# A change to a kernel

A Trainium2 kernel in Tile for eight cores. Each change is traced through the code before it is run; then its result is given, and at the end why.

## The kernel

This version passes the check below.

~~~python
import concourse.tile as tile
import concourse.bass as bass
from concourse import mybir
BF = mybir.dt.bfloat16
F32 = mybir.dt.float32
ALU = mybir.AluOpType
ACT = mybir.ActivationFunctionType
ET = mybir.EngineType
NB = 4
S = 512
D = 256
EPS = 1e-5
def input_shard_spec():
    m = ("core_a", "core_b", "hbm")
    return {"L0_attn_x": (m, None, None), "L0_c": (m, None)}
def kernel(tc, ins, outs):
    nc = tc.nc
    K = Kern(tc, ins, outs)
    K.run()
def bc(ap, shape, axis):
    return ap.unsqueeze(axis).to_broadcast(shape)
class Kern:
    def __init__(self, tc, ins, outs):
        self.tc, self.nc, self.ins, self.out = tc, tc.nc, ins, outs[0]
    def run(self):
        tc = self.tc
        with tc.sbuf_pool(name="w", bufs=1) as self.w, \
                tc.sbuf_pool(name="s", bufs=2) as self.s, \
                tc.tile_pool(name="dr", bufs=2, space=bass.MemoryType.DRAM) as self.dr, \
                tc.psum_pool(name="pg", bufs=2) as self.pg, \
                tc.psum_pool(name="psc", bufs=2) as self.psc, \
                tc.psum_pool(name="py", bufs=1) as self.py:
            with tc.block(schedule_with_timeline_sim=True):
                self.body()
    def gen(self, shape, dt=F32):
        return self.pg.tile(shape, dt, name="gen", tag="gen")
    def st(self, name, shape, dt=BF, bufs=None):
        return self.s.tile(shape, dt, name=name, tag=name, bufs=bufs) if bufs else self.s.tile(shape, dt, name=name, tag=name)
    def wt(self, name, shape, dt=BF):
        return self.w.tile(shape, dt, name=name, tag=name)
    def setup_loads(self):
        nc, I = self.nc, self.ins
        ld = nc.sync.dma_start
        lg = nc.gpsimd.dma_start
        la = nc.scalar.dma_start
        self.xt = [self.wt(f"x{b}", [128, 4, D]) for b in range(NB)]
        x = I["L0_attn_x"]
        def ldx(eng, b):
            eng(out=self.xt[b][:], in_=x[b, :, :].rearrange("(t p) d -> p t d", p=128))
        ldx(ld, 0)
        self.c_nat = self.wt("c_nat", [4, D])
        la(out=self.c_nat[:], in_=I["L0_c"][:, :])
        self.wmod = self.s.tile([128, 2, 6 * D], BF, name="wmod", tag="every", bufs=1)
        la(out=self.wmod[:], in_=I["L0_wmod"][:, :].rearrange("(k p) n -> p k n", p=128))
        self.NV = 98
        self.vst = self.wt("vst", [128, self.NV])
        self.voff = {}
        off = 0
        def vec(name, key, n):
            nonlocal off
            self.voff[name] = (off, n)
            sl = self.vst[:, off:off + n]
            v = I[key]
            if len(v.shape) == 1:
                src = v[:].rearrange("(k p) -> p k", p=128)
            else:
                src = v[:, :].rearrange("(k p) m -> p k m", p=128)
                sl = sl.rearrange("p (k m) -> p k m", m=v.shape[1])
            with nc.allow_non_contiguous_dma(reason="vectors"):
                lg(out=sl, in_=src)
            off += n
        vec("ln1w", "L0_attn_ln1_w", 2)
        vec("ln1b", "L0_attn_ln1_b", 2)
        self.convb_w = self.s.tile([128, 512, 4], BF, name="convbw", tag="gT", bufs=1)
        ld(out=self.convb_w[:].rearrange("p d j -> p (d j)"),
           in_=I["L0_attn_conv_w"][:, :].flatten().partition_broadcast(128))
        self.inw = self.wt("inw", [128, 2, 1024])
        ld(out=self.inw[:], in_=I["L0_attn_in_proj_w"][:, :].rearrange("(k p) n -> p k n", p=128))
        vec("convb", "L0_attn_conv_b", 4)
        vec("dtb", "L0_attn_dt_b", 4)
        vec("Alog", "L0_attn_A_log", 64)
        vec("Dp", "L0_attn_D_param", 4)
        self.xpw = self.wt("xpw", [128, 4, 48])
        ld(out=self.xpw[:], in_=I["L0_attn_x_proj_w"][:, :].rearrange("(k p) n -> p k n", p=128))
        self.dtw = self.wt("dtw", [16, 512])
        ld(out=self.dtw[:], in_=I["L0_attn_dt_w"][:, :])
        def wload(name, key, kt, n, eng):
            t = self.wt(name, [128, kt, n])
            eng(out=t[:], in_=I[key][:, :].rearrange("(k p) n -> p k n", p=128))
            return t
        self.qw = wload("qw", "L0_attn_q_w", 2, D, ld)
        self.kw = wload("kw", "L0_attn_k_w", 2, D, ld)
        self.vw = wload("vw", "L0_attn_v_w", 2, D, ld)
        vec("qb", "L0_attn_q_b", 2)
        vec("kb", "L0_attn_k_b", 2)
        vec("vb", "L0_attn_v_b", 2)
        vec("ln2w", "L0_attn_ln2_w", 2)
        vec("ln2b", "L0_attn_ln2_b", 2)
        vec("b1", "L0_attn_ffn_b1", 8)
        assert off == self.NV, off
        for b in range(1, NB):
            ldx(ld, b)
        self.ow = wload("ow", "L0_attn_o_w", 2, D, ld)
        self.sow = wload("sow", "L0_attn_ssm_out_w", 4, D, ld)
        self.mixb = self.wt("mixb", [128, D])
        ld(out=self.mixb[:], in_=I["L0_attn_mix_weight"][:].partition_broadcast(128))
        self.rows = self.wt("rows", [128, 3, D])
        ld(out=self.rows[:, 0, :], in_=I["L0_attn_o_b"][:].partition_broadcast(128))
        ld(out=self.rows[:, 1, :], in_=I["L0_attn_ffn_b2"][:].partition_broadcast(128))
        ld(out=self.rows[:, 2, :], in_=I["L0_ffn_base_b"][:].partition_broadcast(128))
        self.w1 = wload("w1", "L0_attn_ffn_w1", 2, 1024, ld)
        self.w2 = wload("w2", "L0_attn_ffn_w2", 8, D, ld)
        self.bw_nat = wload("bwn", "L0_ffn_base_w", 2, D, ld)
        self.rw_nat = self.wt("rwn", [8, D])
        ld(out=self.rw_nat[:], in_=I["L0_ffn_router_w"][:, :])
        self.rbb = self.wt("rbb", [128, 8])
        ld(out=self.rbb[:], in_=I["L0_ffn_router_b"][:].partition_broadcast(128))
        self.moew = self.wt("moew", [128, 2, 384])
        with nc.allow_non_contiguous_dma(reason="lora"):
            for k in range(2):
                ld(out=self.moew[:, k, 256:384].rearrange("p (e r) -> p e r", r=16),
                   in_=I["L0_ffn_lora_A"][:, k * 128:(k + 1) * 128, :].rearrange("e p r -> p e r"))
        self.lbw = self.wt("lbw", [128, D])
        ld(out=self.lbw[:], in_=I["L0_ffn_lora_B"][:, :, :].rearrange("e r o -> (e r) o"))
    def v(self, name, i=0):
        o, n = self.voff[name]
        return self.vf[:, o + i:o + i + 1]
    def setup_early(self):
        nc = self.nc
        self.ident = self.wt("ident", [128, 128])
        nc.gpsimd.memset(self.ident[:], 1.0)
        nc.gpsimd.affine_select(self.ident[:], self.ident[:], pattern=[[1, 128]], compare_op=ALU.is_equal,
                                fill=0.0, base=0, channel_multiplier=-1)
        self.mhalf = self.wt("mhalf", [128, 4], F32)
        nc.gpsimd.memset(self.mhalf[:], -0.5)
        self.setup_loads()
        cs = self.wt("cs", [4, D])
        nc.scalar.activation(cs[:], self.c_nat[:], ACT.Silu)
        ps = self.gen([128, 2, 4], BF)
        for k in range(2):
            nc.tensor.transpose(ps[:, k, :], cs[:, k * 128:(k + 1) * 128], self.ident[0:4, 0:4])
        self.scT = self.wt("scT", [128, 2, 4])
        nc.vector.tensor_copy(self.scT[:], ps[:])
        self.scB = self.s.tile([128, 2, 4, 128], BF, name="scB", tag="x3", bufs=1)
        nc.vector.tensor_copy(self.scB[:], bc(self.scT[:], [128, 2, 4, 128], 3))
        self.mod = {k: self.wt("mod_" + k, [128, NB, D]) for k in ("sa", "ca", "ga", "gb")}
        for b in range(NB):
            self.mod_bc(b, 0, [("sa", 0), ("ca", 1)])
    def mod_bc(self, b, col, names):
        nc = self.nc
        ps = self.gen([128, 512])
        for i, (nm, j) in enumerate(names):
            for k in range(2):
                nc.tensor.matmul(ps[:, i * D:(i + 1) * D], self.scB[:, k, b, :], self.wmod[:, k, j * D:(j + 1) * D],
                                 start=(k == 0), stop=(k == 1))
        for i, (nm, j) in enumerate(names):
            src = ps[:, i * D:(i + 1) * D]
            if nm == "ca":
                nc.vector.tensor_scalar(self.mod[nm][:, b, :], src, 1.0, None, op0=ALU.add)
            else:
                nc.vector.tensor_copy(self.mod[nm][:, b, :], src)
    def setup_vec(self):
        nc = self.nc
        self.vf = self.wt("vf", [128, self.NV], F32)
        nc.vector.tensor_copy(self.vf[:], self.vst[:])
        self.cw = self.wt("cw", [128, 4, 2, 512])
        for j in range(4):
            wj = bc(self.convb_w[:, :, j], [128, 2, 512], 1)
            nc.vector.tensor_tensor(self.cw[:, j], self.inw[:, :, 0:512], wj, op=ALU.mult)
        self.A = self.wt("A", [128, 4, 16], F32)
        o, n = self.voff["Alog"]
        nc.scalar.activation(self.A[:].rearrange("p a b -> p (a b)"), self.vf[:, o:o + n], ACT.Exp)
        nc.vector.tensor_scalar(self.A[:], self.A[:], -1.0, None, op0=ALU.mult)
        mk = self.wt("mk", [128, 2], F32)
        pi = self.wt("pi", [128, 1], F32)
        idx = self.wt("idx", [128, 1], mybir.dt.int32)
        nc.gpsimd.iota(idx[:], pattern=[[0, 1]], base=0, channel_multiplier=1)
        i2 = self.wt("i2", [128, 3], mybir.dt.int32)
        nc.vector.tensor_scalar(i2[:, 0:1], idx[:], 16, None, op0=ALU.bitwise_and)
        nc.vector.tensor_scalar(i2[:, 1:2], idx[:], 31, None, op0=ALU.bitwise_and)
        i2f = self.wt("i2f", [128, 3], F32)
        nc.vector.tensor_copy(i2f[:, 0:2], i2[:, 0:2])
        nc.vector.tensor_scalar(mk[:, 1:2], i2f[:, 0:1], 1.0 / 16, None, op0=ALU.mult)
        nc.vector.tensor_scalar(mk[:, 0:1], i2f[:, 0:1], -1.0 / 16, 1.0, op0=ALU.mult, op1=ALU.add)
        self.mk = mk
        aug = self.wt("aug", [128, 2], F32)
        nc.vector.tensor_scalar(aug[:, 0:1], i2f[:, 1:2], 16.0, None, op0=ALU.is_equal)
        nc.vector.tensor_scalar(aug[:, 1:2], i2f[:, 1:2], 0.0, None, op0=ALU.is_equal)
        self.qbm = self.wt("qbm", [128, 2, 2], F32)
        self.kbm = self.wt("kbm", [128, 2, 2], F32)
        for j in range(2):
            for p in range(2):
                nc.vector.tensor_scalar(self.qbm[:, j, p:p + 1], self.v("qb", j), mk[:, p:p + 1], None, op0=ALU.mult)
                nc.vector.tensor_scalar(self.kbm[:, j, p:p + 1], self.v("kb", j), mk[:, p:p + 1], aug[:, p:p + 1],
                                        op0=ALU.mult, op1=ALU.add)
        self.Dd = self.wt("Dd", [128, 4, 128])
        for i in range(4):
            nc.gpsimd.tensor_scalar(self.Dd[:, i, :], self.ident[:], self.v("Dp", i), 0.0, op0=ALU.mult, op1=ALU.add)
    def setup_late(self):
        nc = self.nc
        e = self.s.tile([128, D], F32, name="al_e", tag="x1", bufs=1)
        al = self.s.tile([128, D], F32, name="al", tag="an", bufs=1)
        nc.scalar.activation(e[:], self.mixb[:], ACT.Exp, scale=-1.0)
        nc.vector.tensor_scalar(al[:], e[:], 1.0, None, op0=ALU.add)
        nc.vector.reciprocal(al[:], al[:])
        alb = self.wt("alb", [128, D])
        nc.vector.tensor_copy(alb[:], al[:])
        nc.vector.tensor_scalar(e[:], al[:], -1.0, 1.0, op0=ALU.mult, op1=ALU.add)
        omb = self.wt("omb", [128, D])
        nc.vector.tensor_copy(omb[:], e[:])
        self.owa = self.wt("owa", [128, 2, D])
        nc.gpsimd.tensor_tensor(self.owa[:], self.ow[:], bc(alb[:], [128, 2, D], 1), op=ALU.mult)
        self.sowa = self.wt("sowa", [128, 4, D])
        nc.gpsimd.tensor_tensor(self.sowa[:], self.sow[:], bc(omb[:], [128, 4, D], 1), op=ALU.mult)
        yield
        vbB = self.wt("vbB", [128, 2, 128])
        vo, _ = self.voff["vb"]
        nc.vector.tensor_copy(vbB[:], bc(self.vst[:, vo:vo + 2], [128, 2, 128], 2))
        ps = self.gen([128, D])
        for k in range(2):
            nc.tensor.matmul(ps[:], vbB[:, k, :], self.owa[:, k, :], start=(k == 0), stop=(k == 1))
        ob = self.s.tile([128, D], F32, name="ob", tag="an", bufs=1)
        nc.vector.tensor_tensor(ob[:], self.rows[:, 0, :], alb[:], op=ALU.mult)
        self.obias = self.wt("obias", [128, D])
        nc.vector.tensor_tensor(self.obias[:], ps[:], ob[:], op=ALU.add)
        yield
        for k in range(2):
            ps = self.gen([128, 264], BF)
            for o in range(2):
                nc.tensor.transpose(ps[:, o * 128:(o + 1) * 128], self.bw_nat[:, o, k * 128:(k + 1) * 128], self.ident[:])
            nc.vector.tensor_copy(self.moew[:, k, 0:256], ps[:, 0:256])
        self.rwT = self.wt("rwT", [128, 2, 8])
        ps = self.gen([128, 2, 8], BF)
        for k in range(2):
            nc.tensor.transpose(ps[:, k, :], self.rw_nat[:, k * 128:(k + 1) * 128], self.ident[0:8, 0:8])
        nc.vector.tensor_copy(self.rwT[:], ps[:])
        yield
        for b in range(NB):
            self.mod_bc(b, 0, [("ga", 2), ("gb", 5)])
            yield
        for nm in ("ga", "gb"):
            t = self.mod[nm]
            sg = self.s.tile([128, NB, D], BF, name="sg", tag="sg", bufs=1)
            nc.vector.tensor_scalar(sg[:], t[:], 0.0, 2.0, op0=ALU.is_ge, op1=ALU.mult)
            nc.vector.tensor_scalar(sg[:], sg[:], -1.0, None, op0=ALU.add)
            nc.vector.tensor_tensor(t[:], t[:], sg[:], op=ALU.mult)
            nc.vector.tensor_scalar(t[:], t[:], 0.25, None, op0=ALU.max)
            nc.vector.tensor_tensor(t[:], t[:], sg[:], op=ALU.mult)
            yield
        self.cbT = self.wt("cbT", [128, 2, NB], F32)
        self.sbT = self.wt("sbT", [128, 2, NB], F32)
        for dst, j, add in ((self.sbT, 3, 0.0), (self.cbT, 4, 1.0)):
            ps = self.gen([128, 2, NB])
            for m in range(2):
                for k in range(2):
                    nc.tensor.matmul(ps[:, m, :], self.wmod[:, k, j * D + m * 128:j * D + (m + 1) * 128],
                                     self.scT[:, k, :], start=(k == 0), stop=(k == 1))
            nc.vector.tensor_scalar(dst[:], ps[:], add, None, op0=ALU.add)
        yield
    def stats(self, srcs):
        nc = self.nc
        n = len(srcs)
        bs = self.st("bs", [128, 4, 6], F32)
        mv = self.st("mv", [128, 4, 2], F32)
        for i, a in enumerate(srcs):
            nc.vector.bn_stats(bs[:, i, :], a)
        for i in range(n):
            nc.vector.bn_aggr(mv[:, i, :], bs[:, i, :])
        ve = self.st("ve", [128, 4], F32)
        nc.vector.tensor_scalar(ve[:, 0:n], mv[:, 0:n, 1], EPS, None, op0=ALU.add)
        rs = self.st("rs", [128, 4], F32)
        nc.gpsimd.tensor_tensor(rs[:, 0:n], ve[:, 0:n], self.mhalf[:, 0:n], op=ALU.pow)
        return mv, rs
    def normalise(self, dst, src, mv, rs, i):
        self.nc.vector.tensor_scalar(dst, src, mv[:, i, 0:1], rs[:, i:i + 1], op0=ALU.subtract, op1=ALU.mult)
    def to_channels(self, xn, scale, bias, name, pad=0):
        nc = self.nc
        o = self.st(name, [128, 2, pad + S], bufs=1)
        if pad:
            nc.gpsimd.memset(o[:, :, 0:pad], 0.0)
        ps = self.gen([128, 2, S], BF)
        for c in range(2):
            for t in range(4):
                nc.tensor.transpose(ps[:, c, t * 128:(t + 1) * 128], xn[:, t, c * 128:(c + 1) * 128], self.ident[:])
        for c in range(2):
            nc.scalar.activation(o[:, c, pad:], ps[:, c, :], ACT.Identity, scale=scale[c], bias=bias[c])
        return o
    def phase_a(self, b):
        nc = self.nc
        xt = self.xt[b]
        mv, rs = self.stats([xt[:, t, :] for t in range(4)])
        xh = self.st("xh", [128, 4, D])
        for t in range(4):
            self.normalise(xh[:, t, :], xt[:, t, :], mv, rs, t)
        yield
        h = self.st("h", [128, 4, D], bufs=2)
        self.h[b] = h
        nc.vector.tensor_tensor(xh[:], xh[:], bc(self.mod["ca"][:, b, :], [128, 4, D], 1), op=ALU.mult)
        nc.vector.tensor_tensor(h[:], xh[:], bc(self.mod["sa"][:, b, :], [128, 4, D], 1), op=ALU.add)
        yield
        mv, rs = self.stats([h[:, t, :] for t in range(4)])
        xn = self.st("xh", [128, 4, D])
        for t in range(4):
            self.normalise(xn[:, t, :], h[:, t, :], mv, rs, t)
        yield
        if b == 0:
            self.setup_vec()
        xnT = self.to_channels(xn, [self.v("ln1w", 0), self.v("ln1w", 1)], [self.v("ln1b", 0), self.v("ln1b", 1)],
                               "xnT", pad=3)
        yield
        xc = self.st("xc", [128, 4, S])
        for m in range(4):
            ps = self.gen([128, S])
            i = 0
            for j in range(4):
                for k in range(2):
                    nc.tensor.matmul(ps[:], self.cw[:, j, k, m * 128:(m + 1) * 128], xnT[:, k, j:j + S],
                                     start=(i == 0), stop=(i == 7))
                    i += 1
            nc.scalar.activation(xc[:, m, :], ps[:], ACT.Silu, bias=self.v("convb", m))
        zs = self.st("zs", [128, 4, S])
        for m in range(4):
            ps = self.gen([128, S])
            for k in range(2):
                nc.tensor.matmul(ps[:], self.inw[:, k, 512 + m * 128:512 + (m + 1) * 128], xnT[:, k, 3:3 + S],
                                 start=(k == 0), stop=(k == 1))
            nc.scalar.activation(zs[:, m, :], ps[:], ACT.Silu)
        ps = self.gen([48, S])
        for k in range(4):
            nc.tensor.matmul(ps[:], self.xpw[:, k, :], xc[:, k, :], start=(k == 0), stop=(k == 3))
        dbc = self.st("dbc", [48, S])
        nc.vector.tensor_copy(dbc[:], ps[:])
        dram = self.dr.tile([32, S], BF, name="dbcd", tag="dbcd")
        nc.sync.dma_start(out=dram[:, :], in_=dbc[16:48, :])
        self.dbcd[b] = dram
        dt = self.st("dt", [128, 4, S])
        u = self.st("u", [128, 4, S])
        for m in range(4):
            ps = self.gen([128, S])
            nc.tensor.matmul(ps[:], self.dtw[:, m * 128:(m + 1) * 128], dbc[0:16, :], start=True, stop=True)
            nc.scalar.activation(dt[:, m, :], ps[:], ACT.Softplus, bias=self.v("dtb", m))
        nc.vector.tensor_tensor(u[:], xc[:], dt[:], op=ALU.mult)
        self.ssm[b] = (xc, zs, dt, u)
        yield
        q = self.st("q", [128, 2, 2, S], bufs=1)
        kk = self.st("k", [128, 2, 2, S], bufs=1)
        for dst, w, bias in ((q, self.qw, self.qbm), (kk, self.kw, self.kbm)):
            for j in range(2):
                ps = self.gen([128, S])
                for k in range(2):
                    nc.tensor.matmul(ps[:], w[:, k, j * 128:(j + 1) * 128], xnT[:, k, 3:3 + S],
                                     start=(k == 0), stop=(k == 1))
                for p in range(2):
                    nc.scalar.activation(dst[:, j, p, :], ps[:], ACT.Identity, scale=self.mk[:, p:p + 1],
                                         bias=bias[:, j, p:p + 1])
                yield
        va = self.st("va", [128, 4, 16, 17], bufs=1)
        nc.gpsimd.memset(va[:], 1.0)
        for t2 in range(2):
            ps = self.gen([128, 2, D])
            for i in range(2):
                t = t2 * 2 + i
                for k in range(2):
                    nc.tensor.matmul(ps[:, i, :], xnT[:, k, 3 + t * 128:3 + (t + 1) * 128], self.vw[:, k, :],
                                     start=(k == 0), stop=(k == 1))
            nc.scalar.activation(va[:, t2 * 2:t2 * 2 + 2, :, 0:16],
                                 ps[:].rearrange("p t (h d) -> p t h d", d=16), ACT.Copy)
        self.qkv[b] = (q, kk, va)
        yield
    def attention(self, b):
        nc = self.nc
        q, kk, va = self.qkv[b]
        an = self.st("an", [128, 4, D], bufs=1)
        for j in range(2):
            for p in range(2):
                for half in range(2):
                    ex = self.st("ex", [128, 2, 1280])
                    off = 0
                    offs = []
                    for kb in range(4):
                        wd = S - kb * 128
                        ps = self.psc.tile([128, 2, S], F32, name="sc", tag="sc")
                        for i in range(2):
                            r = 32 * (half * 2 + i)
                            nc.tensor.matmul(ps[:, i, 0:wd], kk[r:r + 32, j, p, kb * 128:(kb + 1) * 128],
                                             q[r:r + 32, j, p, kb * 128:S], start=True, stop=True,
                                             tile_position=(r, 0))
                        nc.scalar.activation(ex[:, :, off:off + wd], ps[:, :, 0:wd], ACT.Exp, scale=0.25)
                        nc.gpsimd.affine_select(ex[:, :, off:off + 128], ex[:, :, off:off + 128],
                                                pattern=[[0, 2], [1, 128]], compare_op=ALU.is_ge, fill=0.0,
                                                base=0, channel_multiplier=-1)
                        offs.append(off)
                        off += wd
                        yield
                    po = self.gen([128, 4, 2, 17])
                    for qb in range(4):
                        for i in range(2):
                            hd = 8 * j + 2 * (half * 2 + i) + p
                            for kb in range(qb + 1):
                                c = offs[kb] + (qb - kb) * 128
                                nc.tensor.matmul(po[:, qb, i, :], ex[:, i, c:c + 128], va[:, kb, hd, :],
                                                 start=(kb == 0), stop=(kb == qb))
                    rc = self.st("rc", [128, 4, 2], F32)
                    nc.vector.reciprocal(rc[:], po[:, :, :, 16])
                    dst = an[:].rearrange("p t (a i c) -> p t a i c", a=4, i=4)
                    h0 = 8 * j + 4 * half + p
                    dst = an[:].rearrange("p t (g i2 e) -> p t g i2 e", i2=2, e=16)
                    g0 = 4 * j + 2 * half
                    nc.vector.tensor_tensor(dst[:, :, g0:g0 + 2, p, :], po[:, :, :, 0:16],
                                            bc(rc[:], [128, 4, 2, 16], 3), op=ALU.mult)
                    yield
        at = self.st("at", [128, 2, S], bufs=1)
        ps = self.gen([128, 2, S], BF)
        for c in range(2):
            for t in range(4):
                nc.tensor.transpose(ps[:, c, t * 128:(t + 1) * 128], an[:, t, c * 128:(c + 1) * 128], self.ident[:])
        nc.scalar.activation(at[:], ps[:], ACT.Copy)
        self.at[b] = at
        yield
    def load_bc(self, b, n4):
        t = self.st("bcast", [128, 2, 4, S], bufs=2)
        src = self.dbcd[b]
        for i in range(2):
            self.nc.sync.dma_start(out=t[:, i].rearrange("p n s -> p (n s)"),
                                   in_=src[i * 16 + n4 * 4:i * 16 + n4 * 4 + 4, :].flatten().partition_broadcast(128))
        return t
    def scan_unit(self, b, dp):
        nc = self.nc
        xc, zs, dt, u = self.ssm[b]
        y = self.py.tile([128, 2, S], F32, name="y", tag="y")
        if dp == 0:
            self.yT[b] = self.st("yT", [128, 4, S], bufs=1)
        for i in range(2):
            m = dp * 2 + i
            nc.tensor.matmul(y[:, i, :], self.Dd[:, m, :], xc[:, m, :], start=True, stop=False)
        for n in range(16):
            if n % 4 == 0:
                bt = self.load_bc(b, n // 4)
            da = self.st("da", [128, 2, S], F32, bufs=3)
            for i in range(2):
                m = dp * 2 + i
                nc.scalar.activation(da[:, i, :], dt[:, m, :], ACT.Exp, scale=self.A[:, m, n:n + 1])
            bb = self.st("bb", [128, 2, S], bufs=3)
            nc.vector.tensor_tensor(bb[:], u[:, dp * 2:dp * 2 + 2, :], bc(bt[:, 0, n % 4, :], [128, 2, S], 1),
                                    op=ALU.mult)
            hh = self.st("hh", [128, 2, S], bufs=3)
            for i in range(2):
                nc.vector.tensor_tensor_scan(hh[:, i, :], da[:, i, :], bb[:, i, :], 0.0, op0=ALU.mult, op1=ALU.add)
            g = self.st("g", [128, 2, S], bufs=3)
            nc.gpsimd.tensor_tensor(g[:], hh[:], bc(bt[:, 1, n % 4, :], [128, 2, S], 1), op=ALU.mult)
            for i in range(2):
                nc.tensor.matmul(y[:, i, :], self.ident[:], g[:, i, :], start=False, stop=(n == 15))
            yield
        nc.vector.tensor_tensor(self.yT[b][:, dp * 2:dp * 2 + 2, :], y[:], zs[:, dp * 2:dp * 2 + 2, :], op=ALU.mult)
        yield
    def phase_c(self, b):
        nc = self.nc
        at, yT, h = self.at[b], self.yT[b], self.h[b]
        x1 = self.st("x1", [128, 4, D], bufs=1)
        xn = self.st("xh", [128, 4, D])
        for t2 in range(2):
            ps = self.gen([128, 2, D])
            for i in range(2):
                t = t2 * 2 + i
                sl = slice(t * 128, (t + 1) * 128)
                o = ps[:, i, :]
                nc.tensor.matmul(o, self.ident[:], h[:, t, :], start=True, stop=False)
                nc.tensor.matmul(o, self.ident[:], self.obias[:], start=False, stop=False)
                for k in range(2):
                    nc.tensor.matmul(o, at[:, k, sl], self.owa[:, k, :], start=False, stop=False)
                for k in range(4):
                    nc.tensor.matmul(o, yT[:, k, sl], self.sowa[:, k, :], start=False, stop=(k == 3))
            nc.scalar.activation(x1[:, t2 * 2:t2 * 2 + 2, :], ps[:], ACT.Copy)
            mv, rs = self.stats([ps[:, i, :] for i in range(2)])
            for i in range(2):
                self.normalise(xn[:, t2 * 2 + i, :], x1[:, t2 * 2 + i, :], mv, rs, i)
            yield
        h2T = self.to_channels(xn, [self.v("ln2w", 0), self.v("ln2w", 1)], [self.v("ln2b", 0), self.v("ln2b", 1)], "h2T")
        yield
        gT = self.st("gT", [128, 8, S], bufs=1)
        for m in range(8):
            ps = self.gen([128, S])
            for k in range(2):
                nc.tensor.matmul(ps[:], self.w1[:, k, m * 128:(m + 1) * 128], h2T[:, k, :], start=(k == 0), stop=(k == 1))
            nc.scalar.activation(gT[:, m, :], ps[:], ACT.Gelu, bias=self.v("b1", m))
        yield
        x3 = self.st("x3", [128, 4, D], bufs=1)
        for t2 in range(2):
            ps = self.gen([128, 2, D])
            for i in range(2):
                t = t2 * 2 + i
                o = ps[:, i, :]
                nc.tensor.matmul(o, self.ident[:], x1[:, t, :], start=True, stop=False)
                nc.tensor.matmul(o, self.ident[:], self.rows[:, 1, :], start=False, stop=False)
                for k in range(8):
                    nc.tensor.matmul(o, gT[:, k, t * 128:(t + 1) * 128], self.w2[:, k, :], start=False, stop=(k == 7))
            sl = slice(t2 * 2, t2 * 2 + 2)
            nc.vector.tensor_tensor(x3[:, sl, :], ps[:], bc(self.mod["ga"][:, b, :], [128, 2, D], 1), op=ALU.mult)
            nc.vector.tensor_tensor(x3[:, sl, :], x3[:, sl, :], self.xt[b][:, sl, :], op=ALU.add)
            yield
        mv, rs = self.stats([x3[:, t, :] for t in range(4)])
        xn = self.st("xh", [128, 4, D])
        for t in range(4):
            self.normalise(xn[:, t, :], x3[:, t, :], mv, rs, t)
        yield
        h3T = self.to_channels(xn, [self.cbT[:, 0, b:b + 1], self.cbT[:, 1, b:b + 1]],
                               [self.sbT[:, 0, b:b + 1], self.sbT[:, 1, b:b + 1]], "h2T")
        yield
        ps = self.gen([128, 4, 8])
        for t in range(4):
            for k in range(2):
                nc.tensor.matmul(ps[:, t, :], h3T[:, k, t * 128:(t + 1) * 128], self.rwT[:, k, :], start=(k == 0), stop=(k == 1))
        lg = self.st("lg", [128, 4, 8], F32)
        nc.vector.tensor_tensor(lg[:], ps[:], bc(self.rbb[:], [128, 4, 8], 1), op=ALU.add)
        mx = self.st("mx", [128, 4, 8], F32)
        for t in range(4):
            nc.vector.max(mx[:, t, :], lg[:, t, :])
        ge = self.st("ge", [128, 4, 8], F32)
        nc.vector.tensor_tensor(ge[:], lg[:], mx[:, :, 1:2].to_broadcast([128, 4, 8]), op=ALU.is_ge)
        nc.vector.tensor_tensor(lg[:], lg[:], mx[:, :, 0:1].to_broadcast([128, 4, 8]), op=ALU.subtract)
        we = self.st("we", [128, 4, 8], F32)
        nc.scalar.activation(we[:], lg[:], ACT.Exp)
        nc.vector.tensor_tensor(we[:], we[:], ge[:], op=ALU.mult)
        sm = self.st("sm", [128, 4], F32)
        nc.vector.reduce_sum(sm[:], we[:], axis=mybir.AxisListType.X)
        nc.vector.reciprocal(sm[:], sm[:])
        nc.vector.tensor_scalar(sm[:], sm[:], 2.0, None, op0=ALU.mult)
        nc.vector.tensor_tensor(we[:], we[:], bc(sm[:], [128, 4, 8], 2), op=ALU.mult)
        yield
        for t in range(4):
            if t % 2 == 0:
                ob = self.st("obuf", [128, 2, D])
            ps = self.gen([128, 384])
            for k in range(2):
                nc.tensor.matmul(ps[:], h3T[:, k, t * 128:(t + 1) * 128], self.moew[:, k, :], start=(k == 0), stop=(k == 1))
            axw = self.st("axw", [128, 128])
            nc.vector.tensor_tensor(axw[:].rearrange("p (e r) -> p e r", r=16),
                                    ps[:, 256:384].rearrange("p (e r) -> p e r", r=16),
                                    bc(we[:, t, :], [128, 8, 16], 2), op=ALU.mult)
            pt = self.gen([128, 128], BF)
            nc.tensor.transpose(pt[:], axw[:], self.ident[:])
            axT = self.st("axT", [128, 128])
            nc.scalar.activation(axT[:], pt[:], ACT.Copy)
            o = ps[:, 0:256]
            nc.tensor.matmul(o, axT[:], self.lbw[:], start=False, stop=False, skip_group_check=True)
            nc.tensor.matmul(o, self.ident[:], self.rows[:, 2, :], start=False, stop=True, skip_group_check=True)
            tmp = self.st("tmp", [128, D])
            nc.vector.tensor_tensor(tmp[:], o, self.mod["gb"][:, b, :], op=ALU.mult)
            nc.vector.tensor_tensor(ob[:, t % 2, :], tmp[:], x3[:, t, :], op=ALU.add)
            if t % 2:
                self.gather(b, ob, t // 2)
            yield
    def gather(self, b, ob, t2):
        tc, nc = self.tc, self.nc
        ev = self.st("every", [128, 8, 2 * D], bufs=1)
        with tc.collective(replica_groups=[list(range(8))], shared_outs=[ev[:]], sems=1) as cc:
            (recv,) = cc.sems
            cc.remote_dma_broadcast_einops(ev[:], ob[:].rearrange("p t d -> p (t d)"), remote_sem=recv,
                                           repeat="R p f -> S p R f")
            cc.wait_inc(recv, 16, acquire=[ev[:]])
        for r in range(8):
            nc.sync.dma_start(out=self.out[r * NB + b, t2 * 256:(t2 + 1) * 256, :].rearrange("(t p) d -> p t d", p=128),
                              in_=ev[:, r, :].rearrange("p (t d) -> p t d", d=D))
    def body(self):
        self.h, self.ssm, self.qkv, self.at, self.yT, self.dbcd = {}, {}, {}, {}, {}, {}
        self.setup_early()
        for _ in self.phase_a(0):
            pass
        def chain(*gs):
            for g in gs:
                yield from g
        for b in range(NB):
            bg = []
            if b == 0:
                bg.append(self.setup_late())
            if b > 0:
                bg.append(self.phase_c(b - 1))
            bg.append(self.attention(b))
            if b + 1 < NB:
                bg.append(self.phase_a(b + 1))
            bg = chain(*bg)
            nbg = 8 * 5 + 1 + (20 if b else 10) + (11 if b + 1 < NB else 0)
            done, total, acc = 0, 34, 0
            for dp in range(2):
                for _ in self.scan_unit(b, dp):
                    done += 1
                    while acc * total < done * nbg:
                        acc += 1
                        if next(bg, "end") == "end":
                            acc = 10 ** 9
            for _ in bg:
                pass
        for _ in self.phase_c(NB - 1):
            pass
~~~

## The check

Each version is built for the chip and then run in the instruction-level simulator with its race detector on. The run must end, and the outputs must be finite and agree with the reference within bounds. A version can fail by a data race, a semaphore race, a deadlock, NaN or inf, wrong values, a read of memory that it has not written, or a refusal by the build. The simulator fills memory that was never written with NaN and refuses most reads of bytes that still belong to an earlier tile. Tile gives a tile its slot at its first write; tiles of one tag take their slots in the order in which the code first writes them, while other ready work may be reordered; a deadlock over slots is found when the kernel is built.

## Change 1, to the kernel above

~~~diff
--- before.py
+++ after.py
@@ -32,6 +32,24 @@
                 tc.psum_pool(name="py", bufs=1) as self.py:
             with tc.block(schedule_with_timeline_sim=True):
                 self.body()
+    def act(self, *a, **kw):
+        i = self.nc.scalar.activation(*a, **kw)
+        if self.in_group:
+            for p in self.act_prev:
+                self.order(i, p)
+            self.act_prev = []
+            if self.act_gate is not None:
+                self.order(i, self.act_gate)
+            self.act_gate = i
+        else:
+            if self.act_gate is not None:
+                self.order(i, self.act_gate)
+            self.act_prev.append(i)
+        return i
+    def order(self, later, earlier):
+        self.tc.add_manual_dep(later.ins, earlier.ins.name,
+                               mybir.DependencyInfo(mybir.DependencyClass.NoSync, mybir.DependencyReason.DATA),
+                               reason="activation table order")
     def gen(self, shape, dt=F32):
         return self.pg.tile(shape, dt, name="gen", tag="gen")
     def st(self, name, shape, dt=BF, bufs=None):
@@ -67,12 +85,12 @@
                 src = v[:, :].rearrange("(k p) m -> p k m", p=128)
                 sl = sl.rearrange("p (k m) -> p k m", m=v.shape[1])
             with nc.allow_non_contiguous_dma(reason="vectors"):
-                lg(out=sl, in_=src)
+                (la if key == "L0_attn_A_log" else ld)(out=sl, in_=src)
             off += n
         vec("ln1w", "L0_attn_ln1_w", 2)
         vec("ln1b", "L0_attn_ln1_b", 2)
         self.convb_w = self.s.tile([128, 512, 4], BF, name="convbw", tag="gT", bufs=1)
-        ld(out=self.convb_w[:].rearrange("p d j -> p (d j)"),
+        la(out=self.convb_w[:].rearrange("p d j -> p (d j)"),
            in_=I["L0_attn_conv_w"][:, :].flatten().partition_broadcast(128))
         self.inw = self.wt("inw", [128, 2, 1024])
         ld(out=self.inw[:], in_=I["L0_attn_in_proj_w"][:, :].rearrange("(k p) n -> p k n", p=128))
@@ -135,7 +153,7 @@
         nc.gpsimd.memset(self.mhalf[:], -0.5)
         self.setup_loads()
         cs = self.wt("cs", [4, D])
-        nc.scalar.activation(cs[:], self.c_nat[:], ACT.Silu)
+        self.act(cs[:], self.c_nat[:], ACT.Silu)
         ps = self.gen([128, 2, 4], BF)
         for k in range(2):
             nc.tensor.transpose(ps[:, k, :], cs[:, k * 128:(k + 1) * 128], self.ident[0:4, 0:4])
@@ -169,7 +187,7 @@
             nc.vector.tensor_tensor(self.cw[:, j], self.inw[:, :, 0:512], wj, op=ALU.mult)
         self.A = self.wt("A", [128, 4, 16], F32)
         o, n = self.voff["Alog"]
-        nc.scalar.activation(self.A[:].rearrange("p a b -> p (a b)"), self.vf[:, o:o + n], ACT.Exp)
+        self.act(self.A[:].rearrange("p a b -> p (a b)"), self.vf[:, o:o + n], ACT.Exp)
         nc.vector.tensor_scalar(self.A[:], self.A[:], -1.0, None, op0=ALU.mult)
         mk = self.wt("mk", [128, 2], F32)
         pi = self.wt("pi", [128, 1], F32)
@@ -200,7 +218,7 @@
         nc = self.nc
         e = self.s.tile([128, D], F32, name="al_e", tag="x1", bufs=1)
         al = self.s.tile([128, D], F32, name="al", tag="an", bufs=1)
-        nc.scalar.activation(e[:], self.mixb[:], ACT.Exp, scale=-1.0)
+        self.act(e[:], self.mixb[:], ACT.Exp, scale=-1.0)
         nc.vector.tensor_scalar(al[:], e[:], 1.0, None, op0=ALU.add)
         nc.vector.reciprocal(al[:], al[:])
         alb = self.wt("alb", [128, D])
@@ -283,7 +301,7 @@
             for t in range(4):
                 nc.tensor.transpose(ps[:, c, t * 128:(t + 1) * 128], xn[:, t, c * 128:(c + 1) * 128], self.ident[:])
         for c in range(2):
-            nc.scalar.activation(o[:, c, pad:], ps[:, c, :], ACT.Identity, scale=scale[c], bias=bias[c])
+            self.act(o[:, c, pad:], ps[:, c, :], ACT.Identity, scale=scale[c], bias=bias[c])
         return o
     def phase_a(self, b):
         nc = self.nc
@@ -308,6 +326,10 @@
         xnT = self.to_channels(xn, [self.v("ln1w", 0), self.v("ln1w", 1)], [self.v("ln1b", 0), self.v("ln1b", 1)],
                                "xnT", pad=3)
         yield
+        self.xnT[b] = xnT
+    def phase_a_silu(self, b):
+        nc = self.nc
+        xnT = self.xnT[b]
         xc = self.st("xc", [128, 4, S])
         for m in range(4):
             ps = self.gen([128, S])
@@ -317,14 +339,18 @@
                     nc.tensor.matmul(ps[:], self.cw[:, j, k, m * 128:(m + 1) * 128], xnT[:, k, j:j + S],
                                      start=(i == 0), stop=(i == 7))
                     i += 1
-            nc.scalar.activation(xc[:, m, :], ps[:], ACT.Silu, bias=self.v("convb", m))
+            self.act(xc[:, m, :], ps[:], ACT.Silu, bias=self.v("convb", m))
         zs = self.st("zs", [128, 4, S])
         for m in range(4):
             ps = self.gen([128, S])
             for k in range(2):
                 nc.tensor.matmul(ps[:], self.inw[:, k, 512 + m * 128:512 + (m + 1) * 128], xnT[:, k, 3:3 + S],
                                  start=(k == 0), stop=(k == 1))
-            nc.scalar.activation(zs[:, m, :], ps[:], ACT.Silu)
+            self.act(zs[:, m, :], ps[:], ACT.Silu)
+        self.xz[b] = (xc, zs)
+    def phase_a_dt(self, b):
+        nc = self.nc
+        xc, zs = self.xz[b]
         ps = self.gen([48, S])
         for k in range(4):
             nc.tensor.matmul(ps[:], self.xpw[:, k, :], xc[:, k, :], start=(k == 0), stop=(k == 3))
@@ -338,10 +364,15 @@
         for m in range(4):
             ps = self.gen([128, S])
             nc.tensor.matmul(ps[:], self.dtw[:, m * 128:(m + 1) * 128], dbc[0:16, :], start=True, stop=True)
-            nc.scalar.activation(dt[:, m, :], ps[:], ACT.Softplus, bias=self.v("dtb", m))
+            self.in_group = True
+            self.act(dt[:, m, :], ps[:], ACT.Softplus, bias=self.v("dtb", m))
+            self.in_group = False
         nc.vector.tensor_tensor(u[:], xc[:], dt[:], op=ALU.mult)
         self.ssm[b] = (xc, zs, dt, u)
         yield
+    def phase_a_qkv(self, b):
+        nc = self.nc
+        xnT = self.xnT[b]
         q = self.st("q", [128, 2, 2, S], bufs=1)
         kk = self.st("k", [128, 2, 2, S], bufs=1)
         for dst, w, bias in ((q, self.qw, self.qbm), (kk, self.kw, self.kbm)):
@@ -351,7 +382,7 @@
                     nc.tensor.matmul(ps[:], w[:, k, j * 128:(j + 1) * 128], xnT[:, k, 3:3 + S],
                                      start=(k == 0), stop=(k == 1))
                 for p in range(2):
-                    nc.scalar.activation(dst[:, j, p, :], ps[:], ACT.Identity, scale=self.mk[:, p:p + 1],
+                    self.act(dst[:, j, p, :], ps[:], ACT.Identity, scale=self.mk[:, p:p + 1],
                                          bias=bias[:, j, p:p + 1])
                 yield
         va = self.st("va", [128, 4, 16, 17], bufs=1)
@@ -363,7 +394,7 @@
                 for k in range(2):
                     nc.tensor.matmul(ps[:, i, :], xnT[:, k, 3 + t * 128:3 + (t + 1) * 128], self.vw[:, k, :],
                                      start=(k == 0), stop=(k == 1))
-            nc.scalar.activation(va[:, t2 * 2:t2 * 2 + 2, :, 0:16],
+            self.act(va[:, t2 * 2:t2 * 2 + 2, :, 0:16],
                                  ps[:].rearrange("p t (h d) -> p t h d", d=16), ACT.Copy)
         self.qkv[b] = (q, kk, va)
         yield
@@ -385,7 +416,7 @@
                             nc.tensor.matmul(ps[:, i, 0:wd], kk[r:r + 32, j, p, kb * 128:(kb + 1) * 128],
                                              q[r:r + 32, j, p, kb * 128:S], start=True, stop=True,
                                              tile_position=(r, 0))
-                        nc.scalar.activation(ex[:, :, off:off + wd], ps[:, :, 0:wd], ACT.Exp, scale=0.25)
+                        self.act(ex[:, :, off:off + wd], ps[:, :, 0:wd], ACT.Exp, scale=0.25)
                         nc.gpsimd.affine_select(ex[:, :, off:off + 128], ex[:, :, off:off + 128],
                                                 pattern=[[0, 2], [1, 128]], compare_op=ALU.is_ge, fill=0.0,
                                                 base=0, channel_multiplier=-1)
@@ -414,7 +445,7 @@
         for c in range(2):
             for t in range(4):
                 nc.tensor.transpose(ps[:, c, t * 128:(t + 1) * 128], an[:, t, c * 128:(c + 1) * 128], self.ident[:])
-        nc.scalar.activation(at[:], ps[:], ACT.Copy)
+        self.act(at[:], ps[:], ACT.Copy)
         self.at[b] = at
         yield
     def load_bc(self, b, n4):
@@ -439,7 +470,7 @@
             da = self.st("da", [128, 2, S], F32, bufs=3)
             for i in range(2):
                 m = dp * 2 + i
-                nc.scalar.activation(da[:, i, :], dt[:, m, :], ACT.Exp, scale=self.A[:, m, n:n + 1])
+                self.act(da[:, i, :], dt[:, m, :], ACT.Exp, scale=self.A[:, m, n:n + 1])
             bb = self.st("bb", [128, 2, S], bufs=3)
             nc.vector.tensor_tensor(bb[:], u[:, dp * 2:dp * 2 + 2, :], bc(bt[:, 0, n % 4, :], [128, 2, S], 1),
                                     op=ALU.mult)
@@ -470,20 +501,28 @@
                     nc.tensor.matmul(o, at[:, k, sl], self.owa[:, k, :], start=False, stop=False)
                 for k in range(4):
                     nc.tensor.matmul(o, yT[:, k, sl], self.sowa[:, k, :], start=False, stop=(k == 3))
-            nc.scalar.activation(x1[:, t2 * 2:t2 * 2 + 2, :], ps[:], ACT.Copy)
+            self.act(x1[:, t2 * 2:t2 * 2 + 2, :], ps[:], ACT.Copy)
             mv, rs = self.stats([ps[:, i, :] for i in range(2)])
             for i in range(2):
                 self.normalise(xn[:, t2 * 2 + i, :], x1[:, t2 * 2 + i, :], mv, rs, i)
             yield
         h2T = self.to_channels(xn, [self.v("ln2w", 0), self.v("ln2w", 1)], [self.v("ln2b", 0), self.v("ln2b", 1)], "h2T")
         yield
+        self.c1[b] = (x1, h2T)
+    def phase_c_gelu(self, b):
+        nc = self.nc
+        x1, h2T = self.c1[b]
         gT = self.st("gT", [128, 8, S], bufs=1)
         for m in range(8):
             ps = self.gen([128, S])
             for k in range(2):
                 nc.tensor.matmul(ps[:], self.w1[:, k, m * 128:(m + 1) * 128], h2T[:, k, :], start=(k == 0), stop=(k == 1))
-            nc.scalar.activation(gT[:, m, :], ps[:], ACT.Gelu, bias=self.v("b1", m))
-        yield
+            self.act(gT[:, m, :], ps[:], ACT.Gelu, bias=self.v("b1", m))
+        self.gT[b] = gT
+    def phase_c2(self, b):
+        nc = self.nc
+        x1, h2T = self.c1[b]
+        gT = self.gT[b]
         x3 = self.st("x3", [128, 4, D], bufs=1)
         for t2 in range(2):
             ps = self.gen([128, 2, D])
@@ -519,7 +558,7 @@
         nc.vector.tensor_tensor(ge[:], lg[:], mx[:, :, 1:2].to_broadcast([128, 4, 8]), op=ALU.is_ge)
         nc.vector.tensor_tensor(lg[:], lg[:], mx[:, :, 0:1].to_broadcast([128, 4, 8]), op=ALU.subtract)
         we = self.st("we", [128, 4, 8], F32)
-        nc.scalar.activation(we[:], lg[:], ACT.Exp)
+        self.act(we[:], lg[:], ACT.Exp)
         nc.vector.tensor_tensor(we[:], we[:], ge[:], op=ALU.mult)
         sm = self.st("sm", [128, 4], F32)
         nc.vector.reduce_sum(sm[:], we[:], axis=mybir.AxisListType.X)
@@ -540,7 +579,7 @@
             pt = self.gen([128, 128], BF)
             nc.tensor.transpose(pt[:], axw[:], self.ident[:])
             axT = self.st("axT", [128, 128])
-            nc.scalar.activation(axT[:], pt[:], ACT.Copy)
+            self.act(axT[:], pt[:], ACT.Copy)
             o = ps[:, 0:256]
             nc.tensor.matmul(o, axT[:], self.lbw[:], start=False, stop=False, skip_group_check=True)
             nc.tensor.matmul(o, self.ident[:], self.rows[:, 2, :], start=False, stop=True, skip_group_check=True)
@@ -562,24 +601,54 @@
             nc.sync.dma_start(out=self.out[r * NB + b, t2 * 256:(t2 + 1) * 256, :].rearrange("(t p) d -> p t d", p=128),
                               in_=ev[:, r, :].rearrange("p (t d) -> p t d", d=D))
     def body(self):
+        self.in_group, self.act_prev, self.act_gate = False, [], None
         self.h, self.ssm, self.qkv, self.at, self.yT, self.dbcd = {}, {}, {}, {}, {}, {}
+        self.xnT, self.xz, self.c1, self.gT = {}, {}, {}, {}
         self.setup_early()
-        for _ in self.phase_a(0):
-            pass
+        def run(g):
+            for _ in g:
+                pass
+        def group(*fs):
+            self.in_group = True
+            for f, b in fs:
+                f(b)
+            self.in_group = False
+            yield
+        run(self.phase_a(0))
+        run(group((self.phase_a_silu, 0)))
+        run(self.phase_a_dt(0))
         def chain(*gs):
             for g in gs:
                 yield from g
+        def weave(*gs):
+            gs = list(gs)
+            while gs:
+                for g in list(gs):
+                    if next(g, "end") == "end":
+                        gs.remove(g)
+                    else:
+                        yield
+        def take(g, n):
+            for _ in range(n):
+                if next(g, "end") == "end":
+                    return
+                yield
         for b in range(NB):
-            bg = []
+            more = b + 1 < NB
+            at = self.attention(b)
+            parts = []
             if b == 0:
-                bg.append(self.setup_late())
-            if b > 0:
-                bg.append(self.phase_c(b - 1))
-            bg.append(self.attention(b))
-            if b + 1 < NB:
-                bg.append(self.phase_a(b + 1))
-            bg = chain(*bg)
-            nbg = 8 * 5 + 1 + (20 if b else 10) + (11 if b + 1 < NB else 0)
+                parts += [self.phase_a_qkv(0), self.setup_late()]
+            first = ([self.phase_a(b + 1)] if more else []) + ([self.phase_c(b - 1)] if b else [])
+            parts += [weave(*first), take(at, 5)]
+            parts += [group(*(([(self.phase_c_gelu, b - 1)] if b else []) + ([(self.phase_a_silu, b + 1)] if more else [])))]
+            parts += [take(at, 5)]
+            if more:
+                parts += [self.phase_a_dt(b + 1)]
+            last = ([self.phase_c2(b - 1)] if b else []) + [at] + ([self.phase_a_qkv(b + 1)] if more else [])
+            parts += [weave(*last)]
+            bg = chain(*parts)
+            nbg = 41 + (9 if b == 0 else 0) + (15 if b else 0) + (10 if more else 0)
             done, total, acc = 0, 34, 0
             for dp in range(2):
                 for _ in self.scan_unit(b, dp):
@@ -588,7 +657,10 @@
                         acc += 1
                         if next(bg, "end") == "end":
                             acc = 10 ** 9
+            n = 0
             for _ in bg:
-                pass
-        for _ in self.phase_c(NB - 1):
-            pass
+                n += 1
+            print("batch", b, "left over", n)
+        run(self.phase_c(NB - 1))
+        run(group((self.phase_c_gelu, NB - 1)))
+        run(self.phase_c2(NB - 1))
~~~

### Trace

1. Hunks in order.
 - `act` and `order` are added: each activation gets NoSync edges, tracked in `act_prev`, `act_gate` and `in_group`.
 - The `vec` loads move from the gpsimd queue to sync, with `A_log` on scalar. `convb_w` moves to the scalar queue.
 - Every `nc.scalar.activation` becomes `self.act`, with the same operands.
 - `phase_a` splits into `phase_a`, `phase_a_silu`, `phase_a_dt` and `phase_a_qkv`, passing `self.xnT` and `self.xz`.
 - `phase_c` splits into `phase_c`, `phase_c_gelu` and `phase_c2`, passing `self.c1` and `self.gT`.
 - `body` gets `run`, `group`, `weave` and `take`, and a new order. No tag, shape or `bufs` changes: `gen` 2, `sc` 2, `ex` 2, `q`, `k`, `va`, `xnT`, `an`, `x1`, `gT`, `x3`, `h2T` 1, `h` 2, `xh` 2.

2. Queue moves: is a cast now on a hardware queue? The Trainium skill's DMA page ties casts to GpSimd. `vst` is a BF tile; `c_nat`, `wmod` and `xt`, also BF, were already loaded on sync or scalar. The dtypes of the vector inputs are not printed, so no fault can be read from these lines. Each destination is still a separate slice of `vst`, and `setup_vec` reads it afterwards through tracked dependencies.

3. Do the edges of `act` form a cycle by themselves? Outside a group, an activation points to `act_gate`, which is earlier in code. Inside, it points to everything in `act_prev` and to the previous gate, also earlier. With `order(i, p)` passing the later instruction first, every edge runs backward in code order. Alone they close no cycle. `self.in_group` is set in `body` before `setup_early`, so the first call finds it.

4. New names: is each set before it is read? `run(self.phase_a(0))` sets `self.xnT[0]` after its last yield, since `run` exhausts the generator. `phase_a_silu` sets `xz[0]`, and `phase_a_dt(0)` sets `ssm[0]` before `scan_unit(0, 0)`. At b=0 `phase_a_qkv(0)` is chained before `take(at, 5)`, and `attention` looks up `self.qkv[b]` only at its first `next`. `weave(*first)` runs phase_c(b-1) to its end, so `c1` exists before `phase_c_gelu`. These close.

5. `h`, bufs=2, iteration b=1. `weave` alternates phase_a(2) and phase_c(0). Round 2 of phase_a writes `h[2]`, needing the slot of `h[0]`, but the t2=1 matmuls of phase_c(0) reading `h[0]` come just after it in code. Is this circular? Those matmuls need `at[0]`, `yT[0]`, `obias` and a `gen` slot; no `gen` tile is written between the two places by phase_a, and nothing they need depends on `h[2]`. The matmuls can be scheduled first, so the wait ends.

6. `xh`, bufs=2, same weave: phase_a takes one, phase_c the second, and phase_a's second `xh` in round 3 needs the first. The first was last read in round 2 by the `h` add. It is free by then.

7. `xnT`, bufs=1: `xnT[b+1]` is written in `first` of iteration b. The last readers of `xnT[b]` are in `phase_a_qkv(b)`, run in the preceding iteration's last weave, or at b=0 before `first`. Closed.

8. Now `last = ... + [at] + ([self.phase_a_qkv(b + 1)] ...)` at b=0, which is `weave(at, phase_a_qkv(1))`. Before it, `take(at, 5)` ran twice. Attention has 8 passes of 5 yields (four score blocks, then one `po`), plus one: 41. So 10 are spent and passes 3 to 8 remain, all reading `q[0]` and `k[0]`.

9. Rounds by hand:
 - Round 1: attention step 11 (pass 3, kb=0); then qkv step 1 does `ps = self.gen([128, S])` for q, j=0, and two `self.act(dst[:, j, p, :], ...)` writing `q[1]`.
 - Round 2: attention kb=1; qkv takes a second `gen` tile for q, j=1, and writes `q[1]`.
 - Rounds 3 and 4: kb=2 and kb=3; two more `gen` tiles for `k[1]`.
 - Round 5: attention's `po = self.gen([128, 4, 2, 17])` of pass 3.

 Does the write of `q[1]` have a slot? `q = self.st("q", [128, 2, 2, S], bufs=1)` gives one slot, held by `q[0]` until all its accessors are done. Those include the score matmuls of pass 8.

10. Can pass 8 come first? The matmuls for q j=0 and j=1 need only `self.qw` and `xnT[1]`, so they claim the two `gen` slots in code order. Each tile is released only after its two activations, which wait for `q[0]`. Both `gen` slots stay occupied. The `k[1]` tiles and the `po` of pass 3 are later in the same tag, so they get no slot.

11. Can attention finish without `po`? Pass 3's `ex` is read by its `po` matmuls and cannot be released. Pass 4 takes the second `ex` slot once pass 2's `po`, which is earlier in code, is done. Pass 5's `ex` needs pass 3's slot, so its exponential cannot write. At most two score tiles of pass 5 fill `psc`, and then the matmuls stop too. Passes 6 to 8 never read `q[0]`. The cycle is: `q[1]` write → last read of `q[0]` → `ex` slot → `po` of pass 3 → `gen` slot → `q[1]` write.

12. Could reordering escape it? First writes of `gen` tiles keep code order, so `po` cannot jump ahead of the q tiles. Other work such as `scan_unit` uses `py` and releases no `gen` slot. Could the scan's progress change the interleaving? `bg` is one `chain`, so its internal order is fixed. In the version before, `chain` ran `phase_a(b + 1)` only after `attention(b)`, so all reads of `q[b]` came ahead of that write.

13. Other places: `x1` is held from phase_c to phase_c2, and the next one comes an iteration later. `h2T` is read by the gelu before `h3T` takes its slot. `gT` and `x3` follow their earlier holders. `nbg` only paces the work, and the remainder is drained. None comes before the cycle.

14. Weighing: the only certain fault is the slot cycle of `q` (bufs=1) and `gen` (bufs=2) in iteration b=0. Under the stated slot order it holds on every schedule and should be found while the kernel is built. The forecast is a deadlock.

Verdict before the run: it deadlocks (chance of passing: 4 in 100).

### Result

The version deadlocked.

~~~text
concourse.bass_interp.DeadlockException: Deadlock detected!
Tile va_1107 (needed by I-1108, InstMemset from kernel.py::389) is waiting for a slot of tag 'va' (without tag= or offset=, a tile's tag is its name) of pool 's' (bufs=1); all of that tag's slots are held by va_462.
Tile h_1566 (needed by I-1568, InstTensorTensor from kernel.py::317) is waiting for a slot of tag 'h' (without tag= or offset=, a tile's tag is its name) of pool 's' (bufs=2); all of that tag's slots are held by h_241, h_675.
Tile xnT_1654 (needed by I-1655, InstMemset from kernel.py::298) is waiting for a slot of tag 'xnT' (without tag= or offset=, a tile's tag is its name) of pool 's' (bufs=1); all of that tag's slots are held by xnT_709.
Tile gen_1041 (needed by I-1042, InstMatmult from kernel.py::382) is waiting for a slot of tag 'gen' (without tag= or offset=, a tile's tag is its name) of pool 'pg' (bufs=2); all of that tag's slots are held by gen_1019, gen_997.
Tile q_995 (needed by I-1000, InstActivation from kernel.py::36) is waiting for a slot of tag 'q' (without tag= or offset=, a tile's tag is its name) of pool 's' (bufs=1); all of that tag's slots are held by q_416.
Tile ex_1217 (needed by I-1221, InstActivation from kernel.py::36) is waiting for a slot of tag 'ex' (without tag= or offset=, a tile's tag is its name) of pool 's' (bufs=2); all of that tag's slots are held by ex_1133, ex_977.
Tile sc_1240 (needed by I-1241, InstMatmult from kernel.py::416) is waiting for a slot of tag 'sc' (without tag= or offset=, a tile's tag is its name) of pool 'psc' (bufs=2); all of that tag's slots are held by sc_1218, sc_1223.
Tile y_2199 (needed by I-2200, InstMatmult from kernel.py::466) is waiting for a slot of tag 'y' (without tag= or offset=, a tile's tag is its name) of pool 'py' (bufs=1); all of that tag's slots are held by y_1484.
[cut]
~~~

## Trying a fix

Steps 9 to 11 found it: `q_995` waits for `q_416`, `gen_997` and `gen_1019` block `gen_1041`, and `ex_1217` waits behind `ex_977` and `ex_1133`. The message is cut. Attention must finish before `phase_a_qkv(b + 1)`, which also frees `k` and `va` without larger buffers.

~~~diff
--- before.py
+++ after.py
@@ -646,6 +646,8 @@
             if more:
                 parts += [self.phase_a_dt(b + 1)]
-            last = ([self.phase_c2(b - 1)] if b else []) + [at] + ([self.phase_a_qkv(b + 1)] if more else [])
+            last = ([self.phase_c2(b - 1)] if b else []) + [at]
             parts += [weave(*last)]
+            if more:
+                parts += [self.phase_a_qkv(b + 1)]
             bg = chain(*parts)
             nbg = 41 + (9 if b == 0 else 0) + (15 if b else 0) + (10 if more else 0)
~~~

All reads of `q[b]`, `k[b]` and `va[b]` now precede their successors' first writes, and `xnT[b + 1]` is still read before `xnT[b + 2]`. No tile grows and the yield total stays the same. The remaining risk is a hidden cycle through the activation edges or the `h` wait of step 5. The latter needs only `phase_c` work that does not depend on `h[2]`, so a pass is likely. Chance of passing: 88 in 100.

The patched version passed the check.

The run confirms that the new order builds and passes; it was not run on a chip. The patch cures the cycle and gives up weaving the q, k and v projections with `attention(b)` and `phase_c2(b - 1)`; the rest of the change stays. "Attention must finish before `phase_a_qkv(b + 1)`" is too strong: by the slot rule, a second slot for `q`, `k` and `va` would also break the waits, given room for it, which no run tested.

## Why change 1 failed

The rule that decides the case stands under "The check": a tile gets its slot at its first write, and tiles of one tag are first written in code order. So the two `gen` tiles whose readers wait for the slot of `q` fill both `gen` slots and hold back every later `gen` tile, `po` included. Before change 1, `chain` put all of `phase_a(b + 1)` after `attention(b)`, which kept these lines safe.

On a chip. The build stops while the instructions are being ordered, so no program exists and nothing reaches a chip.

The trace in hindsight. The forecast of the trace was right, and steps 10 and 11 decided it: the message prints the slot waits that they derive for `q`, `gen`, `ex` and `sc`. The printed part does not name `po`, which comes after `gen_1041` in code. The counts hold too: `take(at, 5)` twice spends 10 of 41 yields, and four `gen` tiles of q and k come before pass 3's `po` in round 5.

Step 2 left the queue moves open because the vector dtypes are not printed. The patched version keeps those moves and passes, so they are settled for this check. The edges of `act` in step 3 and the `h` wait of step 5 also stay in the patched version. Step 9 stops before the `va` memset of round 5, whose wait the message lists as well.

To carry over. When generators are interleaved, check for each tag of n slots that a new tile's first write follows, in code, the last use of the tile n places before it. Where it does not, check that nothing which this last use needs waits for the new tile, for example because tiles waiting on it take every slot of a shared tag.
